# A change to a kernel

A Trainium2 kernel in raw Bass. Each change is traced through the code before it is run; then its result is given, and at the end why.

## The inputs

The reference program's inputs, by name, type and shape:

~~~text
x: float32 [32, 128, 512]
cond_1024: float32 [32, 512]
L0_cond_weight: float32 [512, 512]
L1_cond_Wx: float32 [512, 512]
L1_cond_Wh: float32 [512, 512]
L1_cond_b: float32 [512]
L2_cond_base_layer: float32 [512, 512]
L2_cond_w1: float32 [512, 512]
L2_cond_b1: float32 [512]
L2_cond_w2: float32 [512, 8192]
L2_cond_b2: float32 [8192]
L2_cond_ln_g: float32 [512]
L2_cond_ln_b: float32 [512]
L3_cond_Wx: float32 [512, 2048]
L3_cond_Wh: float32 [512, 2048]
L3_cond_b: float32 [2048]
~~~

## The kernel

This version passes the check below. Parts that the changes do not touch are left out, as marked.

~~~python
import concourse.bass as bass
from concourse import mybir
from contextlib import ExitStack
B, T, D, H, RANK = 32, 128, 512, 512, 8
P = 128
KC = D // P
STEPS = 4
TOK = STEPS * B
TILES = T // STEPS
LAG = 2
GATES = 4
GW = GATES * P
RH = RANK // 2
BH = B // 2
ZN = STEPS * BH
# ... lines 16 to 23 left out
X2_RING = 3
# ... lines 25 to 29 left out
def build(nc, xT, condT, cond, w0, wx1, wh1, b1T, base, hw1, hb1T, hw2, hb2, ln_g, ln_b, wx3, wh3, b3, out):
    fp32 = mybir.dt.float32
    fp16 = mybir.dt.float16
# ... lines 33 to 37 left out
    with ctx:
        def sb(name, shape, dt=fp32):
            return ctx.enter_context(nc.sbuf_tensor(name, shape, dt))
        def sem(name):
            return ctx.enter_context(nc.semaphore(name))
        def bank(name):
            return ctx.enter_context(nc.psum_tensor(name, [P, 512], fp32))
        w0_hi, w0_lo = sb("w0_hi", [P, KC, D], fp16), sb("w0_lo", [P, KC, D], fp16)
        wx1_hi, wx1_lo = sb("wx1_hi", [P, KC, H], fp16), sb("wx1_lo", [P, KC, H], fp16)
        wh1_hi, wh1_lo = sb("wh1_hi", [P, KC, H], fp16), sb("wh1_lo", [P, KC, H], fp16)
        base_hi, base_lo = sb("base_hi", [P, KC, D], fp16), sb("base_lo", [P, KC, D], fp16)
        a_hi, a_lo = sb("a_hi", [P, 2, KC, P], fp16), sb("a_lo", [P, 2, KC, P], fp16)
        b_hi, b_lo = sb("b_hi", [P, 2, D], fp16), sb("b_lo", [P, 2, D], fp16)
# ... lines 51 to 54 left out
        parts16 = big[:].rearrange("p s n -> p (s n)").bitcast(fp16).rearrange("p (s h n) -> p s h n", s=9, h=2)
        def wx3_part(part, k):
            return parts16[:, WX3_PARTS[k], part]
        def wh3_part(part, k):
            return parts16[:, WH3_PARTS[k], part]
# ... lines 60 to 72 left out
        condT_sb = sb("condT_sb", [P, KC, B])
# ... lines 74 to 84 left out
        s_w0, s_wx1, s_wh1, s_base, s_b, s_a, s_h = (scales[:, n:n + 1] for n in range(1, 8))
# ... lines 86 to 89 left out
        un_rnn = sb("un_rnn", [P, 1])
# ... lines 91 to 96 left out
        m_all = sb("m_all", [P, XT_RING])
        m_least = sb("m_least", [P, 3])
        m_exp = sb("m_exp", [P, XT_RING, 3])
        m_scale = sb("m_scale", [P, XT_RING, 3])
        m_shift = sb("m_shift", [P, 3])
        tile_p = sb("tile_p", [P, XT_RING, 2])
        tile_s = sb("tile_s", [P, TILES, 5])
        tile_g = sb("tile_g", [P, TILES, 5])
        tile_un = sb("tile_un", [P, TILES, 3])
        unused = sb("unused", [P, 1])
        d_un = sb("d_un", [P, KC, B])
        x2_ring = sb("x2_ring", [P, X2_RING, KC * TOK])
        x2T = [x2_ring[:, q].rearrange("p (k t b) -> p k t b", k=KC, t=STEPS) for q in range(X2_RING)]
        b2_sb = x2_ring[0:2 * RANK, X2_RING - 1]
        gates_ring = sb("gates_ring", [P, 2, GW])
        gates_sb = [gates_ring[:, q] for q in range(2)]
        unused16 = gates_ring[:].rearrange("p q n -> p (q n)").bitcast(fp16)
        late = sb("late", [P, KC * D])
        x3T = [late[:, TOK * KC * q:TOK * KC * (q + 1)].rearrange("p (k t b) -> p k t b", k=KC, t=STEPS) for q in range(2)]
        kept = late[:, 1024:1024 + P]
        lstm_hs = late[:, 1024 + P:1024 + P + P // 2].bitcast(fp16)
        zm = sb("zm", [P, 2, STEPS, BH])
        zm16 = sb("zm16", [P, 2, 2, STEPS * BH], fp16)
        xT_sb = [sb(f"xT_sb{q}", [P, KC, STEPS, B]) for q in range(XT_RING)]
        xsT = sb("xsT", [P, KC, STEPS, B])
        x1T = [sb(f"x1T{q}", [P, KC, STEPS, B]) for q in range(2)]
        xw1T = sb("xw1T", [P, KC, STEPS, B])
        xs16 = sb("xs16", [P, 2, KC, TOK], fp16)
        x1_16 = sb("x1_16", [P, 2, KC, TOK], fp16)
        x2_16 = sb("x2_16", [P, 2, KC, TOK], fp16)
# ... lines 127 to 136 stand in the diff
        lstm_h = sb("lstm_h", [P, P])
        lstm_hT = sb("lstm_hT", [P, KC, B])
# ... lines 139 to 145 stand in the diff
        ps_z = bank("ps_z")
        ps_x3 = bank("ps_x3")
        ps_gates = [bank("ps_gates0"), bank("ps_gates1")]
        ps_lr = bank("ps_lr")
        ps_turned = [ps_x3, ps_lr]
        ps_rows = [ps_gates[0], ps_gates[1], ps_gates[0]]
        ps_last_rows = [ps_gates[1], ps_lr]
        ps_late = [ps_l0, ps_l1]
        ps_b = [ps_l0, ps_z]
        ld_cond = sem("ld_cond")
        ld_rows = sem("ld_rows")
        ld_hb1 = sem("ld_hb1")
        ld_w0 = sem("ld_w0")
        ld_wh1 = sem("ld_wh1")
        ld_wx1 = sem("ld_wx1")
        ld_w1 = sem("ld_w1")
        ld_wh3 = [sem(f"ld_wh3_{k}") for k in range(KC)]
        ld_wx3 = [sem(f"ld_wx3_{k}") for k in range(KC)]
        ld_base = sem("ld_base")
        ld_b1 = sem("ld_b1")
        ld_b2 = sem("ld_b2")
        ld_b3 = sem("ld_b3")
        ld_ring = [sem(f"ld_ring{n}") for n in range(RING)]
        ld_x = [sem(f"ld_x{q}") for q in range(XT_RING)]
        st_out = [sem("st_out0"), sem("st_out1")]
        ident_cleared = sem("ident_cleared")
        consts_ready = sem("consts_ready")
        folds_ready = sem("folds_ready")
        ys_ready = sem("ys_ready")
        dve_set = sem("dve_set")
# ... lines 176 to 199 left out
        h0_hi, h0_lo = sem("h0_hi"), sem("h0_lo")
# ... lines 201 to 203 left out
        wh3_hi_ready, wh3_lo_ready = sem("wh3_hi_ready"), sem("wh3_lo_ready")
        wx3_hi_ready, wx3_lo_ready = sem("wx3_hi_ready"), sem("wx3_lo_ready")
        a_hi_ready, a_lo_ready = sem("a_hi_ready"), sem("a_lo_ready")
        b_hi_ready, b_lo_ready = sem("b_hi_ready"), sem("b_lo_ready")
        base_hi_ready, base_lo_ready = sem("base_hi_ready"), sem("base_lo_ready")
        w2_used = sem("w2_used")
        rows_ready = sem("rows_ready")
        b_ps = sem("b_ps")
        a_ps = sem("a_ps")
        m_ready = sem("m_ready")
        m_spread = sem("m_spread")
        tile_s_chain = sem("tile_s_chain")
        tile_s_ready = sem("tile_s_ready")
        tile_g_ready = sem("tile_g_ready")
        tile_un_ready = sem("tile_un_ready")
        xs_ready = sem("xs_ready")
        xs_hi_ready, xs_lo_ready = sem("xs_hi_ready"), sem("xs_lo_ready")
        x1_hi_ready, x1_lo_ready = sem("x1_hi_ready"), sem("x1_lo_ready")
        x2_hi_ready, x2_lo_ready = sem("x2_hi_ready"), sem("x2_lo_ready")
        zm_hi_ready, zm_lo_ready = sem("zm_hi_ready"), sem("zm_lo_ready")
        l0_ps = sem("l0_ps")
        l0_scaled = sem("l0_scaled")
        x1_ready = sem("x1_ready")
        xw1_ps = sem("xw1_ps")
        xw1_ready = sem("xw1_ready")
        z_ready = sem("z_ready")
        zm_ready = sem("zm_ready")
        base_ps, lr_ps = sem("base_ps"), sem("lr_ps")
        lr_ready = sem("lr_ready")
# ... lines 233 to 239 stand in the diff
        rnn_lo_ready = sem("rnn_lo_ready")
        x2_ready = sem("x2_ready")
        gates_ps = sem("gates_ps")
        gates_ready = sem("gates_ready")
        gates_acted = sem("gates_acted")
        added_ready = sem("added_ready")
        cell_ready = sem("cell_ready")
        cell_tanh_ready = sem("cell_tanh_ready")
        lstm_hs_ready, lstm_h_ready = sem("lstm_hs_ready"), sem("lstm_h_ready")
        lstm_hT_ready = sem("lstm_hT_ready")
        lstm_hi_ready = sem("lstm_hi_ready")
        lstm_lo_ready = sem("lstm_lo_ready")
        out_ready = sem("out_ready")
        def a_turned(n, half):
            return ps_turned[n][:].rearrange("p (c b) -> p c b", b=B)[:, :, BH * half:BH * half + BH]
        def a_part(a, n, half):
            return a[:, half, 2 * n:2 * n + 2].rearrange("p k c -> p (k c)").rearrange("p (c b) -> p c b", b=BH)
        def by_row(w):
# ... lines 258 to 263 stand in the diff
            return x.rearrange("p (g k q) -> p g k q", k=KC, q=B)
        def half_gates(half):
            return slice(half * GATES // 2, (half + 1) * GATES // 2)
        def half_columns(half):
            return slice(half * GW // 2, (half + 1) * GW // 2)
        def by_chunk(x):
            return x.rearrange("p (k q) -> p k q", q=B)
        def loaded(w):
            return w.rearrange("p (k n) -> p k n", k=KC)
        def flat(w):
            return w.rearrange("p k n -> p (k n)")
        def chunks_of(half):
            return slice(half * KC // 2, (half + 1) * KC // 2)
        def columns_of(half):
            return slice(half * KC * GW // 2, (half + 1) * KC * GW // 2)
        def half_rows(half):
            return slice(half * D // 2, (half + 1) * D // 2)
        block = ctx.enter_context(nc.Block())
        AHEAD = STEPS * LAG
        LATE = T - AHEAD
        def products_before(t):
            return t + max(t - LATE, 0)
        def sums_before(t):
            return 2 * t + max(t - LATE, 0)
        def in_l0(i):
            return i + 1 < TILES
        def in_rnn(i):
            return i < TILES
        def in_l2(i):
            return i - LAG + 1 < TILES
# ... lines 294 to 297 left out
        def wait(engine, sem_, value):
            if value > 0:
                engine.wait_ge(sem_, value)
# ... lines 301 to 414 left out
        def _(act):
            def high(out_, in_, scale):
                return nc.scalar.activation(out_, in_, ACT.Copy, scale=scale)
# ... lines 418 to 422 left out
            def w0_high(half):
                act.wait_ge(w0_scale_ready, 1)
                high(w0_hi[:, chunks_of(half)], loaded(big[:, W0_SLOT])[:, chunks_of(half)], s_w0).then_inc(w0_hi_ready, 1)
            def wx1_high(half):
                act.wait_ge(wx1_scale_ready, 1)
                high(wx1_hi[:, chunks_of(half)], loaded(big[:, WX1_SLOT])[:, chunks_of(half)], s_wx1).then_inc(wx1_hi_ready, 1)
            def wh1_high(k):
                act.wait_ge(wh1_scale_ready, 1)
                high(wh1_hi[:, k], loaded(big[:, WH1_SLOT])[:, k], s_wh1).then_inc(wh1_hi_ready, 1)
            def xs_high(c):
                act.wait_ge(tile_s_ready, c + 1)
                act.wait_ge(xs_ready, c + 1)
                wait(act, l0_ps, c)
                high(xs16[:, 0], xsT[:].rearrange("p k t b -> p k (t b)"), tile_s[:, c, 0:1]).then_inc(xs_hi_ready, 1)
            def x1_high(c):
                act.wait_ge(x1_ready, c + 1)
                wait(act, xw1_ps, c)
                high(x1_16[:, 0], x1T[c % 2][:].rearrange("p k t b -> p k (t b)"), tile_s[:, c, 1:2])\
# ... lines 441 to 450 left out
            def wx3_high(k, half):
# ... lines 452 to 454 left out
                wait(act, wx3_lo_ready, 2 * k - 1)
                high(wx3_part(0, k)[:, columns_of(half)], wx3_staged(k)[:, columns_of(half)], s_wx3).then_inc(wx3_hi_ready, 1)
            def wh3_high(k, half):
# ... lines 458 to 460 left out
                wait(act, wh3_lo_ready, 2 * k - 1)
                high(wh3_part(0, k)[:, columns_of(half)], wh3_staged(k)[:, columns_of(half)], s_wh3).then_inc(wh3_hi_ready, 1)
# ... lines 463 to 470 left out
            def a_high():
                act.wait_ge(a_scale_ready, 1)
                for n in range(2):
                    act.wait_ge(a_ps, n + 1)
                    for half in range(2):
                        high(a_part(a_hi, n, half), a_turned(n, half), s_a).then_inc(a_hi_ready, 1)
            def base_high(half):
                act.wait_ge(base_scale_ready, 1)
                high(base_hi[:, chunks_of(half)], loaded(late[:])[:, chunks_of(half)], s_base).then_inc(base_hi_ready, 1)
            def b_high():
                act.wait_ge(b_scale_ready, 1)
                for half in range(2):
                    act.wait_ge(b_ps, half + 1)
                    high(b_hi[:, half], ps_b[half][:], s_b).then_inc(b_hi_ready, 1)
            def zm_high(a):
                act.wait_ge(zm_ready, a + 1)
                high(zm16[:, 0], zm[:].rearrange("p h t b -> p h (t b)"), 2.0 ** -Z_SHIFT).then_inc(zm_hi_ready, 1)
            def x2_high(a):
                act.wait_ge(x2_ready, a + 1)
                act.wait_ge(tile_s_ready, a + 1)
                wait(act, base_ps, a)
                high(x2_16[:, 0], x2T[a % X2_RING].rearrange("p k t b -> p k (t b)"), tile_s[:, a, 2:3])\
                    .then_inc(x2_hi_ready, 1)
            def low_rank_share(a):
                act.wait_ge(tile_un_ready, a + 1)
                act.wait_ge(lr_ps, a + 1)
                wait(act, x3_ready, x3_count(a - 1))
                for part in x3_parts(a):
                    high(x3_lr[:, part], ps_lr[:, part], tile_un[:, a, 2:3]).then_inc(lr_ready, 1)
            def x3_high(a):
                act.wait_ge(tile_g_ready, 2 * (a + 1))
                for n, part in enumerate(x3_parts(a)):
                    act.wait_ge(x3_ready, x3_count(a - 1) + n + 1)
                    high(x3_16[a % 2][:, 0].rearrange("p k n -> p (k n)")[:, part],
                         x3T[a % 2].rearrange("p k t b -> p (k t b)")[:, part], tile_g[:, a, 0:1]).then_inc(x3_hi_ready, 1)
            def rnn_tanh(r):
                i, s = r // STEPS, r % STEPS
                act.wait_ge(rnn_pre_ready, r + 1)
                if s == 0:
                    wait(act, x2_lo_ready, i - X2_RING + 1)
# ... lines 511 to 517 stand in the diff
            def lstm_acts(t):
                gates = gates_sb[t % 2]
                act.wait_ge(gates_ready, sums_before(t) + 1)
                nc.scalar.activation(gates[:, 0:2 * P], gates[:, 0:2 * P], ACT.Sigmoid).then_inc(gates_acted, 1)
                act.wait_ge(gates_ready, sums_before(t) + 2)
                nc.scalar.activation(gates[:, 3 * P:GW], gates[:, 3 * P:GW], ACT.Tanh).then_inc(gates_acted, 1)
                if t >= LATE:
                    act.wait_ge(gates_ready, sums_before(t) + 3)
                nc.scalar.activation(gates[:, 2 * P:3 * P], gates[:, 2 * P:3 * P], ACT.Sigmoid).then_inc(gates_acted, 1)
            def lstm_tanh(t):
                act.wait_ge(cell_ready, t + 1)
                nc.scalar.activation(cell_tanh[:], cell[:], ACT.Tanh).then_inc(cell_tanh_ready, 1)
            def lstm(t):
                lstm_acts(t)
                lstm_tanh(t)
            act.dma_start(condT_sb[:], condT).then_inc(ld_cond, 16)
            act.dma_start(ln_rows[:, 0], cond).then_inc(ld_rows, 16)
            act.dma_start(ln_rows[:, 1], ln_g.partition_broadcast(B)).then_inc(ld_rows, 16)
            act.dma_start(ln_rows[:, 2], ln_b.partition_broadcast(B)).then_inc(ld_rows, 16)
            act.dma_start(hb1T_sb[:], hb1T).then_inc(ld_hb1, 16)
            act.wait_ge(consts_ready, 1)
            nc.scalar.activation(unused[:], cell[:, 0:1], ACT.Sqrt)
            act.wait_ge(ld_w0, 16)
            squares(big[:, SQ_SLOT], big[:, W0_SLOT], 1)
            act.wait_ge(ln_var_ready, 1)
            nc.scalar.activation(ln_s[:, 1:2], ln_s[:, 0:1], ACT.Sqrt).then_inc(ln_root_ready, 1)
            act.wait_ge(ld_wx1, 16)
            unused_squares(big[:, WX1_SLOT], 2, 1)
            act.wait_ge(dsum_parts, 1)
            nc.scalar.activation(folded, ps_x3[:], ACT.Copy).then_inc(dsum_moved, 1)
            w0_high(0)
            act.wait_ge(aeT_ps, 1)
            nc.scalar.activation(aeT, ps_z[:, 0:P].rearrange("p (k b) -> p k b", b=B), ACT.Copy).then_inc(aeT_ready, 1)
            xs_high(0)
            w0_high(1)
            wx1_high(0)
            act.wait_ge(d_var_ready, 1)
            nc.scalar.activation(root_d, var_d, ACT.Sqrt).then_inc(d_root_ready, 1)
            act.wait_ge(u_parts, 1)
            act.wait_ge(dsum_ready, 1)
            nc.scalar.activation(folded, ps_z[:], ACT.Copy).then_inc(u_moved, 1)
# ... lines 559 to 565 stand in the diff
            for oc in range(KC):
                wh1_high(oc)
            x1_high(0)
            copy_rows(0)
            wx3_squares(0)
            xs_high(1)
            wx3_squares(1)
            wx3_squares(2)
            wx3_squares(3)
            x1_high(1)
            rnn(0)
            wx3_high(0, 0)
            wx3_high(0, 1)
            wx3_high(1, 0)
            rnn(1)
            wx3_high(1, 1)
            xs_high(2)
            wx3_high(2, 0)
            wx3_high(2, 1)
            copy_rows(1)
            rnn(2)
            base_squares()
            wx3_high(3, 0)
            wx3_high(3, 1)
            rnn(3)
            a_high()
            wh3_squares(0)
            x2_high(0)
            rnn(4)
            base_high(0)
# ... lines 596 to 600 left out
            nc.scalar.activation(unused[:], s_h, ACT.Sigmoid)
# ... lines 602 to 619 left out
            high(lstm_h16[:, 0], condT_sb[:], tile_g[:, 0, 1:2]).then_inc(lstm_hi_ready, 1)
# ... lines 621 to 667 left out
        def _(dve):
# ... lines 669 to 675 left out
            def over_power(out_, in_, top):
                return nc.vector.tensor_scalar(out_.bitcast(i32), in_.bitcast(i32), -1.0, float((127 + 127 + top) << 23),
                                               ALU.mult, ALU.add)
            def half_exponents(x):
                linked(nc.vector.tensor_scalar(x.bitcast(i32), x.bitcast(i32), 0.5, float(127 << 22), ALU.mult, ALU.add))
                linked(exponents(x, x))
            def low(out_, in_, scale, hi):
                return nc.vector.scalar_tensor_tensor(out_, in_, scale, hi, ALU.mult, ALU.subtract)
# ... lines 684 to 689 left out
            def xs(c):
                x_landed(dve, c)
                wait(dve, xs_lo_ready, c)
# ... lines 693 to 714 left out
                                               scales[:, 1:3].unsqueeze(1).broadcast_to([P, n, 2]), ALU.mult))
                linked(over_power(tile_s[:, c:c + n, 3:5], tile_p[:, cols], 0))
            def w0_low(half):
                dve.wait_ge(w0_hi_ready, half + 1)
                low(flat(w0_lo[:, chunks_of(half)]), flat(loaded(big[:, W0_SLOT])[:, chunks_of(half)]), s_w0,
                    flat(w0_hi[:, chunks_of(half)])).then_inc(w0_lo_ready, 1)
            def wx1_low(half):
                dve.wait_ge(wx1_hi_ready, half + 1)
                low(flat(wx1_lo[:, chunks_of(half)]), flat(loaded(big[:, WX1_SLOT])[:, chunks_of(half)]), s_wx1,
                    flat(wx1_hi[:, chunks_of(half)])).then_inc(wx1_lo_ready, 1)
            def wh1_low(k):
                dve.wait_ge(wh1_hi_ready, k + 1)
                low(wh1_lo[:, k], loaded(big[:, WH1_SLOT])[:, k], s_wh1, wh1_hi[:, k]).then_inc(wh1_lo_ready, 1)
            def xs_low(c):
                dve.wait_ge(xs_hi_ready, c + 1)
                low(xs16[:, 1], xsT[:].rearrange("p k t b -> p k (t b)"), tile_s[:, c, 0:1], xs16[:, 0])\
                    .then_inc(xs_lo_ready, 1)
            def x1(c):
                linked(nc.vector.tensor_scalar(d_un[:], dT[:], tile_s[:, c, 3:4], None, ALU.mult))
                wait(dve, x2_ready, c - 1)
                dve.wait_ge(l0_ps, c + 1)
                nc.vector.tensor_tensor(x1T[c % 2][:], ps_l0[:].rearrange("p (k t b) -> p k t b", t=STEPS, b=B),
                                        d_un[:].unsqueeze(2).broadcast_to([P, KC, STEPS, B]), ALU.mult)\
                  .then_inc(l0_scaled, 1)
                dve.wait_ge(l0_scaled, c + 1)
                nc.vector.tensor_tensor(x1T[c % 2][:], x1T[c % 2][:], xT_sb[c % XT_RING][:], ALU.add).then_inc(x1_ready, 1)
            def x1_low(c):
                dve.wait_ge(x1_hi_ready, c + 1)
                low(x1_16[:, 1], x1T[c % 2][:].rearrange("p k t b -> p k (t b)"), tile_s[:, c, 1:2], x1_16[:, 0])\
# ... lines 744 to 749 stand in the diff
                  .then_inc(xw1_ready, 1)
            def rnn_sums(r):
                i, s = r // STEPS, r % STEPS
# ... lines 753 to 768 stand in the diff
                nc.vector.tensor_tensor(x2T[i % X2_RING], x2T[i % X2_RING], x1T[i % 2][:], ALU.add).then_inc(x2_ready, 1)
            def l3_scale(n, columns, top):
                linked(nc.vector.tensor_reduce(l3_exps[:, n:n + 1], absmax_all[:, columns], AX.X, ALU.max))
                linked(nc.vector.tensor_scalar(l3_exps[:, n:n + 1], l3_exps[:, n:n + 1], LEAST ** 2, None, ALU.max))
                linked(exponents(l3_exps[:, n:n + 1], l3_exps[:, n:n + 1]))
                half_exponents(l3_exps[:, n:n + 1])
                return over_power(l3_scales[:, n:n + 1], l3_exps[:, n:n + 1], top)
            def wx3_scale():
                dve.wait_ge(absmax_spread, 5)
                l3_scale(0, slice(8, 12), TOP).then_inc(wx3_scale_ready, 1)
            def wx3_low(k, half):
                dve.wait_ge(wx3_hi_ready, 2 * k + half + 1)
                if half == 0:
                    wait(dve, wx3_lo_ready, 2 * k)
                low(wx3_part(1, k)[:, columns_of(half)], wx3_staged(k)[:, columns_of(half)], s_wx3,
                    wx3_part(0, k)[:, columns_of(half)]).then_inc(wx3_lo_ready, 1)
            def wh3_scale():
                dve.wait_ge(absmax_spread, 8)
                l3_scale(1, slice(12, 16), WH3_TOP).then_inc(wh3_scale_ready, 1)
                dve.wait_ge(wh3_scale_ready, 1)
                dve.wait_ge(wx3_scale_ready, 1)
                linked(over_power(un_wh3[:], s_wh3, 0))
                linked(nc.vector.tensor_tensor(link[:, 0:1], s_wx3, un_wh3[:], ALU.mult))
                linked(nc.vector.tensor_copy(link[:, 1:2], s_wx3))
                linked(over_power(x3_cap[:], link[:, 0:1], 0))
                linked(nc.vector.tensor_tensor(x3_cap[:], x3_cap[:], s_h, ALU.mult))
            def wh3_low(k, half):
                dve.wait_ge(wh3_hi_ready, 2 * k + half + 1)
                if half == 0:
                    wait(dve, wh3_lo_ready, 2 * k)
                low(wh3_part(1, k)[:, columns_of(half)], wh3_staged(k)[:, columns_of(half)], s_wh3,
# ... lines 800 to 809 left out
            def a_low():
                for n in range(2):
                    dve.wait_ge(a_hi_ready, 2 * n + 2)
                    for half in range(2):
                        low(a_part(a_lo, n, half), a_turned(n, half), s_a, a_part(a_hi, n, half)).then_inc(a_lo_ready, 1)
            def base_diagonal():
                dve.wait_ge(ld_base, 16)
                for k in range(KC):
                    own = late[:, D * k + P * k:D * k + P * k + P]
                    nc.vector.scalar_tensor_tensor(own, ident[:], 2.0, own, ALU.mult, ALU.add).then_inc(base_ready, 1)
# ... lines 820 to 826 left out
            def base_low(half):
                dve.wait_ge(base_hi_ready, half + 1)
                low(flat(base_lo[:, chunks_of(half)]), flat(loaded(late[:])[:, chunks_of(half)]), s_base,
# ... lines 830 to 844 left out
            def x3_bound():
                nc.vector.tensor_scalar(bounds[:, 2:3], exps[:, 5:6], bounds[:, 1:2], bounds[:, 0:1], ALU.mult, ALU.add)\
# ... lines 847 to 863 left out
            def b_low():
                for half in range(2):
                    dve.wait_ge(b_hi_ready, half + 1)
                    low(b_lo[:, half], ps_b[half][:], s_b, b_hi[:, half]).then_inc(b_lo_ready, 1)
            def x2_low(a):
                dve.wait_ge(x2_hi_ready, a + 1)
                low(x2_16[:, 1], x2T[a % X2_RING].rearrange("p k t b -> p k (t b)"), tile_s[:, a, 2:3], x2_16[:, 0])\
# ... lines 871 to 877 left out
            def zm_low(a):
                dve.wait_ge(zm_hi_ready, a + 1)
                low(zm16[:, 1], zm[:].rearrange("p h t b -> p h (t b)"), 2.0 ** -Z_SHIFT, zm16[:, 0]).then_inc(zm_lo_ready, 1)
            def x3_first(a):
                dve.wait_ge(tile_un_ready, a + 1)
                wait(dve, st_out[a % 2], 16 * (a // 2))
                dve.wait_ge(base_ps, a + 1)
                for n, part in enumerate(x3_parts(a)):
                    dve.wait_ge(lr_ready, x3_count(a - 1) + n + 1)
                    nc.vector.scalar_tensor_tensor(x3T[a % 2].rearrange("p k t b -> p (k t b)")[:, part], ps_x3[:, part],
                                                   tile_un[:, a, 1:2], x3_lr[:, part], ALU.mult, ALU.add).then_inc(x3_ready, 1)
            def x3_low(a):
                for n, part in enumerate(x3_parts(a)):
                    dve.wait_ge(x3_hi_ready, x3_count(a - 1) + n + 1)
                    low(x3_16[a % 2][:, 1].rearrange("p k n -> p (k n)")[:, part],
                        x3T[a % 2].rearrange("p k t b -> p (k t b)")[:, part], tile_g[:, a, 0:1],
                        x3_16[a % 2][:, 0].rearrange("p k n -> p (k n)")[:, part]).then_inc(x3_lo_ready, 1)
            def lstm_sums(t):
                a, gates = t // STEPS, gates_sb[t % 2]
                dve.wait_ge(tile_un_ready, a + 1)
                def sums(psum, columns):
                    nc.vector.scalar_tensor_tensor(gates[:, columns], psum[:, columns], tile_un[:, a, 0:1],
                                                   b3_sb[:, columns], ALU.mult, ALU.add).then_inc(gates_ready, 1)
                dve.wait_ge(gates_ps, products_before(t) + 1)
                sums(ps_gates[t % 2], half_columns(0))
                if t < LATE:
                    sums(ps_gates[t % 2], half_columns(1))
                else:
                    dve.wait_ge(gates_ps, products_before(t) + 2)
                    sums(ps_late[t % 2], slice(3 * P, GW))
                    sums(ps_late[t % 2], slice(2 * P, 3 * P))
            def lstm_cell(t):
# ... lines 910 to 915 left out
                nc.vector.tensor_tensor(cell[:], kept, added[:], ALU.add).then_inc(cell_ready, 1)
            def lstm_turned(t):
# ... lines 918 to 922 left out
                if t + 1 < T:
# ... lines 924 to 926 left out
                    nc.vector.transpose(lstm_h16[:, 0], by_chunk(lstm_hs)).then_inc(lstm_hi_ready, 1)
                nc.vector.tensor_tensor(lstm_h[:], gates[:, 2 * P:3 * P], cell_tanh[:], ALU.mult).then_inc(lstm_h_ready, 1)
                dve.wait_ge(lstm_h_ready, t + 1)
                nc.vector.transpose(lstm_hT[:], by_chunk(lstm_h[:])).then_inc(lstm_hT_ready, 1)
# ... lines 931 to 934 left out
            def lstm_out(t):
# ... lines 936 to 942 left out
                nc.vector.tensor_tensor(x3T[a % 2][:, :, s], lstm_hT[:], x3T[a % 2][:, :, s], ALU.add).then_inc(out_ready, 1)
# ... lines 944 to 948 left out
            nc.vector.tensor_reduce(fold[:], ident[:].rearrange("p (k b) -> p b k", b=B), AX.X, ALU.add).then_inc(folds_ready, 1)
            nc.vector.tensor_reduce(same_b[:], ident[:].rearrange("p (g b) -> p b g", b=BH), AX.X, ALU.add)\
# ... lines 951 to 954 left out
            nc.vector.tensor_scalar(ysT[:], condT_sb[:], float(D) ** -0.5, None, ALU.mult).then_inc(ys_ready, 1)
            magnitude(0, condT_sb[:].rearrange("p k b -> p (k b)")).then_inc(cond_max_ready, 1)
# ... lines 957 to 961 left out
            nc.vector.tensor_scalar(ln_s[:, 0:1], moments[:, 1:2], LN_EPS, None, ALU.add).then_inc(ln_var_ready, 1)
# ... lines 963 to 968 left out
            linked(nc.vector.tensor_scalar(ln_s[:, 2:3], ln_s[:, 2:3], -0.5, 1.5, ALU.mult, ALU.add))
            linked(nc.vector.tensor_tensor(ln_s[:, 3:4], ln_s[:, 2:3], ln_s[:, 1:2], ALU.mult))
            linked(nc.vector.tensor_scalar(ae, ln_rows[:, 0], moments[:, 0:1], ln_s[:, 3:4], ALU.subtract, ALU.mult))
            linked(nc.vector.tensor_tensor(ae, ae, ln_rows[:, 1], ALU.mult))
            nc.vector.tensor_tensor(ae, ae, ln_rows[:, 2], ALU.add).then_inc(ae_ready, 1)
            dve.wait_ge(absmax_spread, 1)
            linked(nc.vector.tensor_scalar(exps[:, 7:8], absmax_all[:, 0:1], 1.0, None, ALU.max))
            linked(exponents(exps[:, 7:8], exps[:, 7:8]))
            over_power(scales[:, 7:8], exps[:, 7:8], TOP).then_inc(h_scale_ready, 1)
            weight_scale(1, 2, w0_scale_ready)
            dve.wait_ge(h_scale_ready, 1)
            linked(nc.vector.tensor_scalar(m_shift[:, 0:1], s_h, 2.0 ** -(TOP - 3), None, ALU.mult))
            tile_scales(0, 1, 0)
            weight_scale(2, 3, wx1_scale_ready)
            dve.wait_ge(w0_scale_ready, 1)
            dve.wait_ge(wx1_scale_ready, 1)
            tile_undo(0, 1, 0)
            w0_low(0)
            dve.wait_ge(dsum_ready, 1)
            nc.vector.tensor_scalar(var_d, ps_rnn[:, 0:P].rearrange("p (k b) -> p k b", b=B), L0_EPS, None, ALU.add)\
              .then_inc(d_var_ready, 1)
            xs_low(0)
            w0_low(1)
            dve.wait_ge(d_root_ready, 1)
            linked(nc.vector.reciprocal(root_d, root_d))
            linked(nc.vector.tensor_tensor(newton_d, root_d, root_d, ALU.mult))
            linked(nc.vector.tensor_tensor(newton_d, newton_d, var_d, ALU.mult))
            linked(nc.vector.tensor_scalar(newton_d, newton_d, -0.5, 1.5, ALU.mult, ALU.add))
            linked(nc.vector.tensor_tensor(dT[:], newton_d, root_d, ALU.mult))
            dve.wait_ge(u_ps, 1)
            dve.wait_ge(ld_hb1, 16)
            nc.vector.tensor_tensor(hyperT, ps_l1[:, 0:P].rearrange("p (k b) -> p k b", b=B),
# ... lines 1001 to 1007 stand in the diff
            linked(over_power(un_rnn[:], un_rnn[:], 0))
            wx1_low(1)
            x1(0)
            wh1_low(0)
            x_magnitude(1, 1)
            xs(1)
            x_magnitude(2, 2)
            x1_low(0)
            tile_scales(1, XT_RING - 2, 1)
            wh1_low(1)
            xs_low(1)
            wh1_low(2)
            xs(2)
            wh1_low(3)
            dve.wait_ge(ld_b1, 16)
            xw1(0)
            tile_undo(1, XT_RING - 2, 1)
            x1(1)
            rnn_sums(0)
            wx3_scale()
            x1_low(1)
            rnn_out(0)
            wx3_low(0, 0)
            rnn_sums(1)
            wx3_low(0, 1)
            rnn_out(1)
            wx3_low(1, 0)
            wx3_low(1, 1)
            rnn_sums(2)
# ... lines 1037 to 1086 left out
            low(lstm_h16[:, 1], condT_sb[:], tile_g[:, 0, 1:2], lstm_h16[:, 0]).then_inc(lstm_lo_ready, 1)
# ... lines 1088 to 1184 left out
        def _(pe):
            def folded_parts(psum, xT_, w):
                for k in range(KC):
                    last = nc.tensor.matmul(psum[B * k:B * k + B, :], xT_[:, k], w[:, k], start=True, stop=True,
                                            tile_position=(0, B * k))
                return last
            def unfolded(psum, chunk):
                for k in range(KC):
                    last = nc.tensor.matmul(psum[:, B * k:B * k + B], chunk(k), fold[:], start=True, stop=True)
                return last
            def w2_unit(n):
# ... lines 1196 to 1202 left out
                if k == 0:
                    for psum, columns in parts:
                        for j in range(RH):
                            at = RANK * (q // 2) + RH * (q % 2) + j
                            nc.tensor.matmul(psum[B * j:B * j + B, columns], ident[0:2 * RANK, at:at + 1].broadcast_to([2 * RANK, B]),
                                             b2_sb[:, columns], start=True, stop=False, tile_position=(0, B * j))
                pe.wait_ge(ld_ring[n % RING], 16 * (n // RING + 1))
                for psum, columns in parts:
                    for j in range(RH):
                        last = nc.tensor.matmul(psum[B * j:B * j + B, columns], hyperT[:, k],
                                                ring[:, n % RING, D * j + columns.start:D * j + columns.stop],
                                                start=False, stop=(k == KC - 1), tile_position=(0, B * j))
                last.then_inc(w2_used, 1)
            def turn_a():
                pe.wait_ge(rows_ready, 2)
                for n in range(2):
                    for k in range(2):
                        for q in range(2):
                            at = P * (2 * k + q)
                            last = nc.tensor.transpose(ps_turned[n][:, at:at + P], a_rows[:, q, P * (2 * n + k):P * (2 * n + k) + P], ident[:])
                    last.then_inc(a_ps, 1)
            def move_b():
# ... lines 1225 to 1227 left out
                for half in range(2):
                    for q in range(2):
                        at = BH * RH * q
                        last = nc.tensor.matmul(ps_b[half][at:at + BH * RH, :], half_ident[:, half], b_rows[:, q],
                                                start=True, stop=True, tile_position=(0, at))
                    last.then_inc(b_ps, 1)
            def split_product(psum, w_parts, x_parts):
                (w_hi, w_lo), (x_hi, x_lo) = w_parts, x_parts
                triples = [(w, x) for ws, xs_ in ((w_hi, x_hi), (w_hi, x_lo), (w_lo, x_hi)) for w, x in zip(ws, xs_)]
                for n, (w, x) in enumerate(triples):
                    last = nc.tensor.matmul(psum, w, x, start=(n == 0), stop=(n == len(triples) - 1))
                return last
            def chunks(w, oc):
                return [w[:, k, P * oc:P * oc + P] for k in range(KC)]
            def dense(psum, w_hi, w_lo, x16, outs):
                for oc in outs:
                    last = split_product(psum[:, TOK * oc:TOK * oc + TOK], (chunks(w_hi, oc), chunks(w_lo, oc)),
                                         [[x16[:, part, k] for k in range(KC)] for part in range(2)])
                return last
            def of_half(x, half):
                return x.rearrange("p (t b) -> p t b", t=STEPS)[:, :, BH * half:BH * half + BH]
            def l0(c):
                pe.wait_ge(xs_lo_ready, c + 1)
                wait(pe, l0_scaled, c)
                dense(ps_l0, w0_hi, w0_lo, xs16, range(KC)).then_inc(l0_ps, 1)
            def l1(c, outs=range(KC)):
                if outs[0] == 0:
                    pe.wait_ge(x1_lo_ready, c + 1)
                    wait(pe, xw1_ready, c)
                last = dense(ps_l1, wx1_hi, wx1_lo, x1_16, outs)
                if outs[-1] == KC - 1:
                    last.then_inc(xw1_ps, 1)
            def z(a):
                pe.wait_ge(x2_lo_ready, a + 1)
                wait(pe, zm_ready, a)
                for half in range(2):
                    last = split_product(ps_z[:, ZN * half:ZN * half + ZN],
                                         [[w[:, half, k] for k in range(KC)] for w in (a_hi, a_lo)],
                                         [[of_half(x2_16[:, part, k], half) for k in range(KC)] for part in range(2)])
                last.then_inc(z_ready, 1)
            def x3_base(a, outs):
                if outs[0] == 0:
                    wait(pe, x3_ready, x3_count(a - 1))
                last = dense(ps_x3, base_hi, base_lo, x2_16, outs)
                if outs[-1] == KC - 1:
                    last.then_inc(base_ps, 1)
            def x3_low_rank(a):
                pe.wait_ge(zm_lo_ready, a + 1)
                wait(pe, lr_ready, x3_count(a - 1))
                for half in range(2):
                    if a == 0:
                        pe.wait_ge(b_lo_ready, half + 1)
                    for oc in range(KC):
                        last = split_product(of_half(ps_lr[:, TOK * oc:TOK * oc + TOK], half),
                                             [[w[:, half, P * oc:P * oc + P]] for w in (b_hi, b_lo)],
                                             [[zm16[:, part, half]] for part in range(2)])
                last.then_inc(lr_ps, 1)
            def gates_products(t, of_step, w, start, stop, halves=(0, 1)):
                for half in halves if t >= LATE else (0,):
                    bank = ps_gates[t % 2] if half == 0 else ps_late[t % 2]
                    columns, gates = (half_columns(half), half_gates(half)) if t >= LATE else (slice(0, GW), slice(0, GATES))
                    for j in range(KC):
                        last = nc.tensor.matmul(by_chunk_of_gate(bank[B * j:B * j + B, columns]), of_step, tile_columns(w, j)[:, gates],
                                                start=start, stop=stop, tile_position=(0, B * j))
                return last
            def gates_x(t):
                x16, at = x3_16[t // STEPS % 2], B * (t % STEPS)
                wait(pe, gates_ready, sums_before(t - 1))
                if t == LATE:
                    pe.wait_ge(l0_scaled, TILES)
                    pe.wait_ge(xw1_ready, TILES)
                halves = ((0, 1), (2, 3)) if t == 0 else ((0, 1, 2, 3),)
                for n, chunks_ in enumerate(halves):
                    if t % STEPS == 0:
                        pe.wait_ge(x3_hi_ready, x3_count(t // STEPS - 1) + n + 1)
                    for w_part in range(2):
                        for k in chunks_:
                            gates_products(t, x16[:, 0, k, at:at + B], wx3_part(w_part, k), w_part == 0 and k == 0, False)
                for n, chunks_ in enumerate(halves):
                    if t % STEPS == 0:
                        pe.wait_ge(x3_lo_ready, x3_count(t // STEPS - 1) + n + 1)
                    for k in chunks_:
                        gates_products(t, x16[:, 1, k, at:at + B], wx3_part(0, k), False, False)
            def gates_h(t, halves, parts, final):
                triples = [(part, w_part, k) for part, w_part in parts for k in range(KC)]
                for n, (part, w_part, k) in enumerate(triples):
                    last = gates_products(t, lstm_h16[:, part, k], wh3_part(w_part, k), False,
                                          final and n == len(triples) - 1, halves)
                return last
            def lstm(t):
                pe.wait_ge(lstm_hi_ready, t + 1)
                gates_h(t, (0,), ((0, 0), (0, 1)), False)
                pe.wait_ge(lstm_lo_ready, t + 1)
                gates_h(t, (0,), ((1, 0),), True).then_inc(gates_ps, 1)
# ... lines 1322 to 1336 stand in the diff
            pe.wait_ge(ys_ready, 2)
            pe.wait_ge(sq_ready, 1)
            folded_parts(ps_x3, ysq, w0_sq).then_inc(dsum_parts, 1)
            pe.wait_ge(ae_ready, 1)
            for k in range(KC):
                last = nc.tensor.transpose(ps_z[:, B * k:B * k + B], ae[:, P * k:P * k + P], ident[0:B, 0:B])
            last.then_inc(aeT_ps, 1)
            pe.wait_ge(dsum_moved, 1)
            unfolded(ps_rnn, lambda k: folded[:, P * k:P * k + P]).then_inc(dsum_ready, 1)
            pe.wait_ge(ld_w1, 16)
            pe.wait_ge(aeT_ready, 1)
            folded_parts(ps_z, aeT, w1_sb).then_inc(u_parts, 1)
            pe.wait_ge(u_moved, 1)
            unfolded(ps_l1, lambda k: folded[:, P * k:P * k + P]).then_inc(u_ps, 1)
            pe.wait_ge(w0_lo_ready, 2)
            l0(0)
            w2_unit(0)
            w2_unit(1)
            w2_unit(2)
            w2_unit(3)
            pe.wait_ge(wx1_lo_ready, 2)
            l1(0)
            l0(1)
            pe.wait_ge(wh1_lo_ready, KC)
            pe.wait_ge(h0_lo, 1)
            rnn(0)
            w2_unit(4)
            rnn(1)
            w2_unit(5)
            w2_unit(6)
# ... lines 1367 to 1480 left out
~~~

## The check

Each version is built for the chip and then run in the instruction-level simulator with its race detector on. The run must end, and the outputs must be finite and agree with the reference within bounds. A version can fail by a data race, a semaphore race, a deadlock, NaN or inf, wrong values, a read of memory that it has not written, or a refusal by the build. The simulator fills memory that was never written with NaN and refuses most reads of bytes that still belong to an earlier tile. The race detector takes semaphore waits and drains, with what follows from them, as order. Queue order serves between TensorE's matmuls and transposes, except in the row-tile case below; on another engine it does not order a compute instruction's write after an earlier compute instruction's read, whatever the distance. It also counts as data races, when nothing orders them, two engines on one PSUM bank and 32-partition quadrant, reads included; two matmuls from different row tiles of one tiling mode into one bank and quadrant; and two Pool instructions in which different Q7 cores both read or both write the same 16 partitions, the cores being counted from each operand's start partition. A wait on an engine's compute instruction covers its earlier compute instructions. Most reads of SBUF or PSUM bytes last written under another tensor's name are refused, padding included.

## Change 1, to the kernel above

~~~diff
--- before.py
+++ after.py
@@ -127,10 +127,10 @@
         b3_sb = rows[:, 0]
         x3_16 = [rows[:, 1 + q].bitcast(fp16).rearrange("p (h k n) -> p h k n", h=2, k=KC) for q in range(2)]
         x3_lr = rows[:, 3]
-        rnn_half = sb("rnn_half", [P, KC, B])
+        rnn_turned = sb("rnn_turned", [P, KC, B])
         rnn_pre = sb("rnn_pre", [P, KC, B])
         newton = sb("newton", [P, KC, B])
-        rnn_h16 = sb("rnn_h16", [P, KC, 2, B], fp16)
+        rnn_h16 = sb("rnn_h16", [P, 2, KC, B], fp16)
         cell = sb("cell", [P, P])
         added = sb("added", [P, P])
         cell_tanh = sb("cell_tanh", [P, P])
@@ -139,7 +139,7 @@
         lstm_h16 = sb("lstm_h16", [P, 2, KC, B], fp16)
         folded = x1T[1][:].rearrange("p k t b -> p (k t b)")
         ysq, aeT, hyperT = (x[:].rearrange("p (k b) -> p k b", b=B) for x in (added, cell_tanh, lstm_h))
-        var_d, root_d, newton_d = rnn_half[:], rnn_pre[:], newton[:]
+        var_d, root_d, newton_d = rnn_turned[:], rnn_pre[:], newton[:]
         ps_l0 = bank("ps_l0")
         ps_l1 = bank("ps_l1")
         ps_rnn = bank("ps_rnn")
@@ -233,7 +233,7 @@
         x3_ready = sem("x3_ready")
         x3_hi_ready, x3_lo_ready = sem("x3_hi_ready"), sem("x3_lo_ready")
         rnn_ps = sem("rnn_ps")
-        rnn_half_ready = sem("rnn_half_ready")
+        rnn_turned_ready = sem("rnn_turned_ready")
         rnn_pre_ready = sem("rnn_pre_ready")
         rnn_h_ready = sem("rnn_h_ready")
         rnn_hi_ready = sem("rnn_hi_ready")
@@ -258,6 +258,8 @@
             return w.rearrange("(k p) n -> p k n", k=KC)
         def tile_columns(w, j):
             return w.rearrange("p (k g j q) -> p j g k q", k=KC, g=GATES, q=B)[:, j]
+        def hidden_columns(w, j):
+            return w.rearrange("p (k j q) -> p j k q", j=KC, q=B)[:, j]
         def by_gate(x):
             return x.rearrange("p (g k q) -> p g k q", g=GATES, q=B)
         def by_chunk_of_gate(x):
@@ -511,7 +513,7 @@
                 nc.scalar.activation(x2T[i % X2_RING][:, :, s], rnn_pre[:], ACT.Tanh).then_inc(rnn_h_ready, 1)
             def rnn_high(r):
                 act.wait_ge(rnn_h_ready, r + 1)
-                high(rnn_h16[:, :, 0], x2T[r // STEPS % X2_RING][:, :, r % STEPS], s_h).then_inc(rnn_hi_ready, 1)
+                high(rnn_h16[:, 0], x2T[r // STEPS % X2_RING][:, :, r % STEPS], s_h).then_inc(rnn_hi_ready, 1)
             def rnn(r):
                 rnn_tanh(r)
                 rnn_high(r)
@@ -559,7 +561,7 @@
             act.wait_ge(ld_wh1, 16)
             unused_squares(big[:, WH1_SLOT], 3, 2)
             act.wait_ge(h_scale_ready, 1)
-            high(rnn_h16[:, :, 0], condT_sb[:], s_h).then_inc(h0_hi, 1)
+            high(rnn_h16[:, 0], condT_sb[:], s_h).then_inc(h0_hi, 1)
             wx1_high(1)
             act.wait_ge(u_ready, 1)
             nc.scalar.activation(hyperT, hyperT, ACT.Gelu).then_inc(hyper_ready, 1)
@@ -744,6 +746,7 @@
                     .then_inc(x1_lo_ready, 1)
             def xw1(c):
                 dve.wait_ge(xw1_ps, c + 1)
+                wait(dve, rnn_pre_ready, STEPS * c)
                 nc.vector.scalar_tensor_tensor(xw1T[:].rearrange("p k t b -> p k (t b)"),
                                                ps_l1[:].rearrange("p (k n) -> p k n", k=KC), tile_s[:, c, 4:5],
                                                b1T_sb[:].unsqueeze(2).broadcast_to([P, KC, TOK]), ALU.mult, ALU.add)\
@@ -753,16 +756,14 @@
                 dve.wait_ge(rnn_ps, r + 1)
                 if s == 0:
                     dve.wait_ge(xw1_ready, i + 1)
-                sums = ps_rnn[:, 0:2 * P].rearrange("p (k h b) -> p k h b", h=2, b=B)
-                nc.vector.scalar_tensor_tensor(rnn_half[:], sums[:, :, 1], un_rnn[:], xw1T[:, :, s],
-                                               ALU.mult, ALU.add).then_inc(rnn_half_ready, 1)
-                dve.wait_ge(rnn_half_ready, r + 1)
-                nc.vector.scalar_tensor_tensor(rnn_pre[:], sums[:, :, 0], un_rnn[:], rnn_half[:],
+                nc.vector.transpose(rnn_turned[:], by_chunk(ps_rnn[:, 0:P])).then_inc(rnn_turned_ready, 1)
+                dve.wait_ge(rnn_turned_ready, r + 1)
+                nc.vector.scalar_tensor_tensor(rnn_pre[:], rnn_turned[:], un_rnn[:], xw1T[:, :, s],
                                                ALU.mult, ALU.add).then_inc(rnn_pre_ready, 1)
             def rnn_out(r):
                 i, s = r // STEPS, r % STEPS
                 dve.wait_ge(rnn_hi_ready, r + 1)
-                nc.vector.scalar_tensor_tensor(rnn_h16[:, :, 1], x2T[i % X2_RING][:, :, s], s_h, rnn_h16[:, :, 0],
+                nc.vector.scalar_tensor_tensor(rnn_h16[:, 1], x2T[i % X2_RING][:, :, s], s_h, rnn_h16[:, 0],
                                                ALU.mult, ALU.subtract).then_inc(rnn_lo_ready, 1)
             def x2(i):
                 dve.wait_ge(rnn_lo_ready, STEPS * (i + 1))
@@ -1001,7 +1002,7 @@
                                     hb1T_sb[:].unsqueeze(2).broadcast_to([P, KC, B]), ALU.add).then_inc(u_ready, 1)
             wx1_low(0)
             dve.wait_ge(h0_hi, 1)
-            low(rnn_h16[:, :, 1], condT_sb[:], s_h, rnn_h16[:, :, 0]).then_inc(h0_lo, 1)
+            low(rnn_h16[:, 1], condT_sb[:], s_h, rnn_h16[:, 0]).then_inc(h0_lo, 1)
             weight_scale(3, 4, wh1_scale_ready)
             dve.wait_ge(wh1_scale_ready, 1)
             linked(nc.vector.tensor_tensor(un_rnn[:], s_wh1, s_h, ALU.mult))
@@ -1322,15 +1323,15 @@
                 if t >= LATE:
                     gates_h(t, (1,), ((0, 0), (0, 1), (1, 0)), True).then_inc(gates_ps, 1)
             def rnn(r):
-                wait(pe, rnn_lo_ready, r)
-                for oc in range(KC):
-                    at = 2 * B * oc
+                wait(pe, rnn_hi_ready, r)
+                for n, (part, w) in enumerate(((0, wh1_hi), (0, wh1_lo), (1, wh1_hi))):
+                    if part == 1:
+                        wait(pe, rnn_lo_ready, r)
                     for k in range(KC):
-                        nc.tensor.matmul(ps_rnn[:, at:at + 2 * B], wh1_hi[:, k, P * oc:P * oc + P],
-                                         rnn_h16[:, k].rearrange("p h b -> p (h b)"), start=(k == 0), stop=False)
-                    for k in range(KC):
-                        last = nc.tensor.matmul(ps_rnn[:, at:at + B], wh1_lo[:, k, P * oc:P * oc + P], rnn_h16[:, k, 0],
-                                                start=False, stop=(k == KC - 1))
+                        for j in range(KC):
+                            last = nc.tensor.matmul(by_chunk(ps_rnn[B * j:B * j + B, 0:P]), rnn_h16[:, part, k],
+                                                    hidden_columns(w[:, k], j), start=(n == 0 and k == 0),
+                                                    stop=(n == 2 and k == KC - 1), tile_position=(0, B * j))
                 last.then_inc(rnn_ps, 1)
             pe.wait_ge(consts_ready, 2)
             pe.wait_ge(folds_ready, 3)
~~~

### Trace

1. The hunks, in order.
- Buffers: `rnn_half` becomes `rnn_turned`, same shape. `rnn_h16` goes from [P, KC, 2, B] to [P, 2, KC, B], still 512 bytes per partition.
- `var_d` now aliases `rnn_turned`.
- Semaphore `rnn_half_ready` becomes `rnn_turned_ready`.
- New helper `hidden_columns(w, j)`.
- ACT: `rnn_high` and the initial high part write `rnn_h16[:, 0]`.
- DVE: `xw1` gains `wait(dve, rnn_pre_ready, STEPS * c)`.
- DVE: `rnn_sums` transposes `ps_rnn[:, 0:P]` into `rnn_turned`, then does one sum. `rnn_out` and the initial low part use the new layout.
- PE: `rnn` makes h the stationary operand and wh1 the moving one, in four column tiles. It waits on `rnn_hi_ready` first and on `rnn_lo_ready` before part 1.

2. Are the indices right? `w[:, k]` is [128, 512]. `hidden_columns` gives [128, 4, 32], whose element (c, q) is column 128c + 32j + q. The stationary operand `rnn_h16[:, part, k]` is [128, 32]. The product is therefore `ps_rnn[32j + b, 32c + q]` = sum over h-chunk k for batch b and hidden unit 128c + 32j + q. The output `by_chunk(ps_rnn[B * j:B * j + B, 0:P])` is [32, 4, 32], with the same free dimensions as the moving operand. For j = 3, c = 2, q = 5, this is row 96 + b, column 69, hidden unit 357.

3. The DVE transpose works on 32×32 blocks, as the Trainium skill's VectorE page states. Block (j, c) turned gives `rnn_turned[32j + q, c, b]`, so hidden unit 357 lands at partition 101, chunk 2, and 128·2 + 101 = 357. That is the layout of `xw1T[:, :, s]`, [P, KC, B], and of x2T. The indices close.

4. Do the terms match? The old code summed wh1_hi·h_hi + wh1_lo·h_hi in one half and wh1_hi·h_lo in the other, each scaled by `un_rnn`. The new tuples are (0, wh1_hi), (0, wh1_lo), (1, wh1_hi): the same three terms, scaled once, with xw1T added once. The values agree up to rounding.

5. PSUM flags. `start` is true at n = 0, k = 0 for each j, so four matmuls have it, one per quadrant. The Trainium skill's PSUM page says a first matmul clears the 2 KiB bank only on the quadrants it writes. Could j = 1's start spoil j = 0's sum? No: quadrants 0 and 1 are separate, and `tile_position=(0, B * j)` matches the output's start partition. Each start covers all 128 columns, and 11 more matmuls per quadrant accumulate. `stop` comes at n = 2, k = 3. All matmuls have row tile 0, so no row-tile conflict arises. All 128 partitions of columns 0:128 are written before the transpose reads them.

6. Operand legality. The stationary operand has 32 fp16 columns and the moving one 128 elements in a two-level pattern, each run 32 contiguous. The transpose reads fp32 PSUM and writes fp32 SBUF, both [128, 4, 32]. VectorE may read PSUM in any dtype, this is its only tensor input, and each dimension is a multiple of 32. The `lstm_hT` transpose has the same shape and dtype but an SBUF source. The skill names SBUF→SBUF for this transpose and gives no ban on a PSUM source, which leaves a small residue. The following sum has two SBUF tensor inputs, both starting at partition 0.

7. PE overwriting `ps_rnn`. Does `rnn(r)` start before DVE has read the sums of r-1? It waits for `rnn_hi_ready` at r. The r-th increment comes from `rnn_high(r-1)`, after `rnn_h_ready` r, whose tanh waited for `rnn_pre_ready` r. The pre sum itself waited for `rnn_turned_ready` r, so the transpose's read is over. For r = 1 every value is 1; for r = 511, every value is 511. At r = 0 the explicit `pe.wait_ge(h0_lo, 1)` covers the earlier DVE read of `ps_rnn` into `var_d`, issued before that low.

8. `rnn_h16` writes. ACT writes part 0 for r only after `rnn_h_ready` r+1, hence after `rnn_ps` r+1, which follows every matmul of step r. Does it overtake DVE's read of part 0 in `rnn_out(r-1)`? Step r's part-1 matmuls waited for `rnn_lo_ready` r, so `rnn_ps` r+1 carries that read. DVE writes part 1 after `rnn_hi_ready` r+1, which follows the same `rnn_ps`. PE reads part 1 after the low wait. At r = 0 both waits vanish, but `h0_lo` waited on `h0_hi`, so both parts stand.

9. `rnn_turned` rewritten on DVE, where queue order does not order a write after a read. The transpose of r waits for `rnn_ps` r+1, which follows `rnn_hi_ready` r, hence `rnn_pre_ready` r: the reading sum is complete. `rnn_pre` is rewritten after ACT's tanh of r-1 by the same chain. The startup aliases: `var_d` is read by ACT's Sqrt, which `d_root_ready` covers, and by the linked newton product, complete before the later `h0_lo` that PE waits for.

10. `xw1T`. The last reader of tile c-1 is now the pre sum of step 4c-1. Before, it was the half sum, which a wait in the same step covered. Is `xw1(c)` ordered after the new reader? The added wait asks for 4c, exactly the increment of step 4c-1: 4 for c = 1, 64 for c = 16, 124 for c = 31. At c = 0 it is skipped. Can this wait hang? It hangs only if `xw1(c)` precedes `rnn_sums(4c-1)` on DVE. The calls for c ≥ 1 are in lines left out, but the single `xw1T` buffer needed that order in the passing code too, else step 4c-1 would have read the next tile.

11. Deadlock around the earlier PE start. The printed DVE order is `rnn_sums(0)`, `rnn_out(0)`, `rnn_sums(1)`, and ACT's `rnn(0)` comes between on its own queue. PE's new high wait is met no later than the low wait it replaces, and the low wait remains. No cycle is added. `x2(i)` still waits for `rnn_lo_ready` 4(i+1), which follows both readers of x2T.

12. Semaphores. `rnn_hi_ready` is raised by ACT alone, `rnn_turned_ready` and `rnn_pre_ready` by DVE alone, once per step. The new waits name exact counts, so no other increment can meet them.

13. Weighing: no fault is met. The riskiest access is the rewrite of `xw1T` after the pre sum became its last reader, closed by `wait(dve, rnn_pre_ready, STEPS * c)`. Next is the early start of PE on `ps_rnn`, closed by `wait(pe, rnn_hi_ready, r)`. The residue is the PSUM-source transpose and the unprinted call order. The forecast is a pass.

Verdict before the run: it passes the check (chance of passing: 90 in 100).

### Result

The version passed the check. It also gave the right result on a Trainium2 chip.

## Why change 1 passed

A near version failed with a data race:

~~~text
RaceCondition: Single-core race (core 0)
WRITE(xw1T) without proper synchronization with prior op READ(xw1T) which is DVE instruction #277, but this WRITE is only synchronized with DVE instructions through #276.
[cut]
~~~

From that version to this one:

~~~diff
--- before.py
+++ after.py
@@ -747,4 +747,5 @@
             def xw1(c):
                 dve.wait_ge(xw1_ps, c + 1)
+                wait(dve, rnn_pre_ready, STEPS * c)
                 nc.vector.scalar_tensor_tensor(xw1T[:].rearrange("p k t b -> p k (t b)"),
                                                ps_l1[:].rearrange("p (k n) -> p k n", k=KC), tile_s[:, c, 4:5],
~~~

The place most easily broken is the single buffer `xw1T`. In the old `rnn_sums`, its reader was the half sum, and `dve.wait_ge(rnn_half_ready, r + 1)` in the same step completed that read before the next sum. Now the reader is the last instruction of `rnn_sums`. The wait inside the step, `dve.wait_ge(rnn_turned_ready, r + 1)`, covers only the transpose before it. `xw1(c)` rewrites the buffer on the same engine, and by the checker's stated rule queue order on DVE does not order a write after an earlier read. The added `wait(dve, rnn_pre_ready, STEPS * c)` supplies the order: step 4c-1 raises the count to 4c.

Without that line the near version stopped at WRITE(xw1T) against READ(xw1T), DVE #277, with DVE synchronized only through #276. The buffer and the engine fit this. #277 is likely the pre sum and #276 the transpose in front of it; the message names no source lines.

The other reuses are ordered. `wait(pe, rnn_hi_ready, r)` reaches back through tanh and the pre sum to the transpose, so PE does not overwrite `ps_rnn` early. The four `start` matmuls lie in four different quadrants, so none clears another's bits.

The trace in hindsight. The forecast was right. Step 10 decided it: it named the pre sum as the new last reader of `xw1T` and matched the wait to 4c, giving 4, 64 and 124. Step 7 is false in "for r = 511, every value is 511": T is 128 and TILES is 32, so the last step is r = 127 and its values are 127. The ordering argument there is unaffected. Step 6 is false in "each dimension is a multiple of 32": the middle dimension of [128, 4, 32] is 4; what holds is that the 128 partitions and the 128 free elements are each a multiple of 32. Steps 10 and 11 rested partly on left-out calls, and step 9 on the left-out helper `linked`. The simulator pass settles that the unprinted order neither deadlocks nor races there. The right result on a chip settles step 6's doubt about a transpose with a PSUM source, for this shape and dtype.

To carry over. When a change makes a buffer's last reader the final instruction of a step on a non-TensorE engine, check that the next write to that buffer waits on that reader's own semaphore at the exact count, or is ordered after that reader by a drain or by a chain of waits that follows from it, since a wait on the instruction before it does not cover it.
